# Neighbour graph attention with residual, then a top-two mixture of experts

A Trainium2 kernel in raw Bass, and a series of changes to it. Each change is traced through the code, then its result is given.

The kernel normalises the rows of x, gathers each row's neighbours eight at a time, and forms an attention-weighted sum, with further rounds in more_round for rows that have more neighbours. It then adds the projected result to x, routes each row to two experts, and scatters the normalised rows into one region of expert_in per expert. The expert stage works on tiles of 256 rows: the sync engine loads x_in, the tensor engine transposes it into psX and multiplies, the scalar and vector engines make the high and low parts and the hidden layer, and y_out is stored to expert_out at row n * T. GpSimd splits the weights of each expert and afterwards fetches the two expert rows of every token, which the vector engine mixes into x_all with the gates. Each engine runs its own program, and counting semaphores, many primed with starting credits, order the sharing of buffers between engines.

## The inputs

The reference program's inputs, by name, type and shape:

~~~text
x: float32 [4096, 256]
adj: bool [4096, 4096]
L0_gnn_Wq: float32 [256, 256]
L0_gnn_Wk: float32 [256, 256]
L0_gnn_Wv: float32 [256, 256]
L0_ffn_W_router: float32 [256, 8]
L0_ffn_W1: float32 [8, 256, 1024]
L0_ffn_b1: float32 [8, 1024]
L0_ffn_W2: float32 [8, 1024, 256]
L0_ffn_b2: float32 [8, 256]
~~~

## The kernel

This version passes the check below. Parts that the changes do not touch are left out, as marked.

~~~python
from contextlib import ExitStack
import numpy as np
import concourse.bass as bass
from concourse import mybir
F32 = mybir.dt.float32
F32R = mybir.dt.float32r
F16 = mybir.dt.float16
F8 = mybir.dt.float8e4
U8 = mybir.dt.uint8
U16 = mybir.dt.uint16
U32 = mybir.dt.uint32
I32 = mybir.dt.int32
ALU = mybir.AluOpType
ACT = mybir.ActivationFunctionType
AX = mybir.AxisListType
P = 128
N = 4096
C = 256
E = 8
H = 1024
EPS = 1e-5
NEG = -1e30
NT = N // P
CC = C // P
HC = H // P
GT = 4
NG = NT // GT
K = 8
QW = 1024
NQ = N // QW
CODE0 = 0x4000
T = 256
TS = T // P
MAX_TILES = 2 * N // T + E
REGION = N + T
def attention_and_experts(nc, x, adj, Wq, Wk, Wv, Wr, W1, b1, W2, b2, out):
    ctx = ExitStack()
    def sb(name, shape, dt, stack=ctx):
        return stack.enter_context(nc.sbuf_tensor(name, shape, dt))
    def ps(name, shape, dt, stack=ctx):
        return stack.enter_context(nc.psum_tensor(name, shape, dt))
    def sem(name):
        return ctx.enter_context(nc.semaphore(name))
    with ctx:
        xn_rows = nc.dram_tensor("xn_rows", (N, C), F32).ap()
        expert_in = nc.dram_tensor("expert_in", (E * REGION, C), F32).ap()
        expert_out = nc.dram_tensor("expert_out", ((MAX_TILES + 1) * T, C), F32).ap()
        x_all = sb("x_all", [P, NT, C], F32)
        ident = sb("ident", [P, P], F32)
        stats = sb("stats", [P, 2, 6], F32)
        mv = sb("mv", [P, NT, 2], F32)
        rstd = sb("rstd", [P, NT], F32)
        nr = sb("nr", [P, 2, NT], F32)
        wvT = sb("wvT", [P, CC, C], F32)
        wr = sb("wr", [P, CC, E], F32)
        b1T = sb("b1T", [P, E * HC], F32)
        b1e = sb("b1e", [P, 2, HC], F32)
        zero_rows = sb("zero_rows", [P, 1, C], F32)
        tri = sb("tri", [P, P], F32)
# ... lines 60 to 232 left out
        XL = NT // 4
        def wait_alone(eng, what, value):
            eng.wait_ge(what, value)
            if not isinstance(value, int):
                eng.sem_inc(passed[eng.engine], 1)
        block = ctx.enter_context(nc.Block())
        @block.sync
        def _(sp):
# ... lines 241 to 264 left out
            for e in range(E):
                end = sp.value_load(plan[0:1, 2, e:e + 1], min_val=0, max_val=E * REGION - T)
                sp.dma_start(expert_in[bass.ds(end, T), :].rearrange("(s p) c -> p s c", p=P), zero_rows[:].to_broadcast([P, TS, C])).then_inc(tails_zeroed, 16)
            sp.wait_ge(tails_zeroed, E * 16)
            for b in range(2):
                sp.wait_ge(scattered[b], 16 * 2 * GT * (NG // 2))
            sp.dma_start(b2_rows[:].rearrange("p e c -> p (e c)"), b2.rearrange("(a e) c -> a (e c)", a=1).to_broadcast([P, E * C])).then_inc(b2_loaded, 16)
            def tile_row(n):
                return sp.value_load(tile_rows[0:1, bass.ds(n, 1)], min_val=0, max_val=E * REGION - T)
            def load_tile(n, r):
                wait_alone(sp, x_ps, n + 1)
                sp.dma_start(x_in[:], expert_in[bass.ds(r, T), :].rearrange("(s p) c -> p s c", p=P)).then_inc(xin_loaded, 16)
            def store_tile(n):
                wait_alone(sp, yo_ready, n * TS + TS + TS)
                sp.dma_start(expert_out[bass.ds(n * T, T), :].rearrange("(s p) c -> p s c", p=P), y_out[:]).then_inc(yo_stored, 16)
            total = sp.value_load(plan[0:1, 3, 0:1], min_val=E, max_val=MAX_TILES)
            with sp.Fori(total, MAX_TILES + 1) as n:
                sp.dma_start(expert_out[bass.ds(n * T, T), :].rearrange("(s p) c -> p s c", p=P),
                             zero_rows[:].to_broadcast([P, TS, C])).then_inc(rest_zeroed, 16)
            load_tile(0, 0)
            with sp.Fori(1, total) as n:
                load_tile(n, tile_row(n))
                store_tile(n - 1)
            store_tile(total - 1)
            rest = sp.value_load(plan[0:1, 4, 0:1], min_val=1, max_val=MAX_TILES + 1)
            wait_alone(sp, rest_zeroed, rest * 16)
            sp.sem_inc(rest_known, 1)
            with sp.Fori(0, NG) as g:
                wait_alone(sp, mixed, g * GT + GT + GT)
                sp.dma_start(out_t[:, bass.ds(g * GT, GT), :], x_all[:, bass.ds(g * GT, GT), :]).then_inc(out_stored, 16)
            sp.wait_ge(out_stored, 16 * NG)
        @block.gpsimd
        def _(pool):
            pool.memset(ident[:], 0.0).then_inc(zeroed, 1)
            pool.iota(code_i[:], pattern=[[P, NT]], base=CODE0 - 0x400, channel_multiplier=1).then_inc(counted, 1)
            pool.wait_ge(zeroed, 1)
            pool.affine_select(out=ident[:], in_=ident[:], compare_op=ALU.not_equal, fill=1.0, base=0,
                               pattern=[[-1, P]], channel_multiplier=1).then_inc(ident_ready, 1)
            pool.memset(ones[:], 1.0).then_inc(zeroed, 1)
            pool.iota(iota_i[:, 0, :], pattern=[[1, E]], base=0, channel_multiplier=0).then_inc(route_consts, 1)
            pool.iota(iota_i[:, 1, :], pattern=[[REGION, E]], base=0, channel_multiplier=0).then_inc(route_consts, 1)
            pool.iota(tile_n[:], pattern=[[1, MAX_TILES]], base=0, channel_multiplier=0).then_inc(route_consts, 1)
            pool.wait_ge(zeroed, 2)
            pool.affine_select(out=tri[:], in_=ones[:], compare_op=ALU.is_gt, fill=0.0, base=0,
                               pattern=[[1, P]], channel_multiplier=-1).then_inc(route_consts, 1)
            pool.wait_ge(xn_stored, 64)
            def gather(t, u):
                wait_alone(pool, idx_ready, t + 1)
                wait_alone(pool, y_ps, t + 1)
                for k in range(K):
                    pool.indirect_dma_start(nbr[:, u, k, :], None, xn_rows,
                                            bass.IndirectOffsetOnAxis(ap=idx[:, u, k:k + 1], axis=0)).then_inc(gathered[u], 16)
            with pool.Fori(0, NG) as g:
                for u in range(GT):
                    gather(g * GT + u, u)
            pool.wait_ge(rounds_known, 1)
            with pool.Fori(0, NT) as t:
                r = pool.value_load(sched[0:1, 0, bass.ds(t, 1)], min_val=0, max_val=N // K)
                before = pool.value_load(sched[0:1, 1, bass.ds(t, 1)], min_val=0, max_val=NT * N // K)
                with pool.If(r > 0):
                    with pool.Fori(0, r) as i:
                        wait_alone(pool, more_idx, before + i + 1)
                        for k in range(K):
                            pool.indirect_dma_start(nbr[:, 0, k, :], None, xn_rows,
                                                    bass.IndirectOffsetOnAxis(ap=idx[:, 0, k:k + 1], axis=0)).then_inc(more_rows, 16)
            def scatter(g, b, half):
                wait_alone(pool, pos_ready, g + 1)
                for c in range(2):
                    for u in range(GT):
                        pool.indirect_dma_start(expert_in, bass.IndirectOffsetOnAxis(ap=pos[:, b, c, u:u + 1], axis=0),
                                                xg[:, b, u, :], None).then_inc(scattered[b], 16)
                pool.wait_ge(scattered[b], half * (32 * GT) + 32 * GT)
                pool.sem_inc(xg_free, 1)
# ... lines 338 to 340 left out
            def split_weights(e, b):
                wait_alone(pool, w_split, e * 2 + 2)
                pool.dma_start(w1_raw[:], W1[bass.ds(e, 1)].rearrange("a (k p) h -> p (a k) h", p=P)).then_inc(w_raw, 16)
                pool.dma_start(w2_raw[:], W2[bass.ds(e, 1)].rearrange("a (k p) c -> p (a k) c", p=P)).then_inc(w_raw, 16)
                wait_alone(pool, w_used, e + 1)
                wait_alone(pool, w_raw, e * 32 + 32)
                pool.tensor_copy(w1_hi[:, b], w1_raw[:]).then_inc(w_hi, 1)
                pool.tensor_copy(w2_hi[:, b], w2_raw[:]).then_inc(w_hi, 1)
                wait_alone(pool, w_hi, e * 2 + 2)
                pool.tensor_tensor(w1_lo[:, b], w1_raw[:], w1_hi[:, b].bitcast(F32), ALU.subtract).then_inc(w_split, 1)
                pool.tensor_tensor(w2_lo[:, b], w2_raw[:], w2_hi[:, b].bitcast(F32), ALU.subtract).then_inc(w_split, 1)
            pool.wait_ge(planned, 1)
            pool.sem_inc(w_split, 2)
            with pool.Fori(0, E // 2) as e:
                split_weights(e * 2, 0)
                split_weights(e * 2 + 1, 1)
            def fetch(g, b):
                wait_alone(pool, gpos_ready, g + 1)
                for u in range(GT):
                    wait_alone(pool, mixed, g * GT + u + 1)
                    for c in range(2):
                        pool.indirect_dma_start(e_rows[:, u, c, :], None, expert_out,
                                                bass.IndirectOffsetOnAxis(ap=gpos[:, b, c, u:u + 1], axis=0)).then_inc(results[u], 16)
            total = pool.value_load(plan[0:1, 3, 0:1], min_val=E, max_val=MAX_TILES)
            wait_alone(pool, yo_stored, total * 16 + 16)
            pool.wait_ge(rest_known, 1)
            with pool.Fori(0, NG // 2) as g:
                fetch(g * 2, 0)
                fetch(g * 2 + 1, 1)
        @block.vector
        def _(dve):
            dve.sem_inc(codes_used, 2)
            dve.sem_inc(sm_ready, 2)
            dve.memset(half16[:], 0.5).then_inc(half_ready, 1)
            dve.wait_ge(ident_ready, 1)
            dve.tensor_copy(ident16[:], ident[:]).then_inc(cast16, 1)
            dve.wait_ge(counted, 1)
            dve.tensor_copy(code_u[:], code_i[:]).then_inc(cast16, 1)
# ... lines 379 to 389 left out
            def chain(ins):
                nstep[0] += 1
                ins.then_inc(ln_step, 1)
                dve.wait_ge(ln_step, nstep[0])
# ... lines 394 to 400 left out
            for t in range(NT):
                dve.tensor_scalar(row_all[:, t, :], x_all[:, t, :], mv[:, t, 0:1], rstd[:, t:t + 1],
                                  ALU.subtract, ALU.mult).then_inc(xn_ready, 1)
            def shift(g):
                if not isinstance(g, int):
                    dve.wait_ge(deg_ps, g)
                dve.wait_ge(adj_loaded, g * 16 + 16)
                dve.tensor_scalar(adj_f8[:].bitcast(U32), adj_raw[:].bitcast(U32), 6, None,
                                  ALU.logical_shift_left).then_inc(adj_shifted, 1)
            FOUND = 3
            def extract(t, u):
# ... lines 412 to 418 left out
                bits = top[:, b, :].bitcast(U16)
                dve.tensor_scalar(idx[:, u, :], bits, float(CODE0), float(CODE0), ALU.max, ALU.subtract).then_inc(idx_ready, 1)
                dve.tensor_scalar(valid[:, b, :], bits, float(CODE0), None, ALU.is_ge).then_inc(found, 1)
                dve.wait_ge(found, t * FOUND + 2)
                dve.tensor_scalar(neg[:, b, :], valid[:, b, :], -NEG, NEG, ALU.mult, ALU.add).then_inc(found, 1)
            SCORED = K + 2
            def score(t, u, g):
# ... lines 426 to 428 left out
                for k in range(K):
                    dve.tensor_tensor_reduce(out=prod[:, k, :], in0=q_sb[:, b, :], in1=nbr[:, u, k, :], scale=1.0, scalar=0.0,
                                             op0=ALU.mult, op1=ALU.add, accum_out=s[:, b, k:k + 1]).then_inc(scored, 1)
                dve.wait_ge(scored, t * SCORED + K)
                dve.tensor_tensor(sv[:], s[:, b, :], valid[:, b, :], ALU.mult).then_inc(scored, 1)
                dve.wait_ge(scored, t * SCORED + K + 1)
                dve.tensor_tensor(sm[:, b, :], sv[:], neg[:, b, :], ALU.add).then_inc(scored, 1)
                dve.wait_ge(scored, t * SCORED + K + 2)
                dve.tensor_reduce(ml[:, b, 0:1], sm[:, b, :], AX.X, ALU.max, negate=True).then_inc(sm_ready, 1)
# ... lines 438 to 451 left out
            def planning(ins):
                plan_n[0] += 1
                ins.then_inc(plan_step, 1)
                dve.wait_ge(plan_step, plan_n[0])
# ... lines 456 to 469 left out
            MORE = 3 * NQ + 15
            def more_round(n):
                k = [0]
                def then(ins):
                    k[0] += 1
                    ins.then_inc(more_step, 1)
                    wait_alone(dve, more_step, n * MORE + k[0])
                wait_alone(dve, more_adj, n * 16 + 16)
                dve.tensor_scalar(adj_f8[:, :, 0:P].bitcast(U32), adj_raw[:, :, 0:P].bitcast(U32), 6, None,
                                  ALU.logical_shift_left).then_inc(more_shift, 1)
                flat = prod[:].rearrange("p k c -> p (k c)")
                all_q, below = flat[:, 0:QW], flat[:, QW:2 * QW]
                for q in range(NQ):
                    wait_alone(dve, more_codes, n * NQ + q + 1)
                    then(dve.tensor_copy(all_q, codes[:, q % 2, :]))
                    then(dve.scalar_tensor_tensor(below, all_q, run[:, 5:6], all_q, ALU.is_lt, ALU.mult))
                    then(dve.max(best[:, q * K:(q + 1) * K], below))
                then(dve.max(top[:, 0, :], best[:]))
                bits = top[:, 0, :].bitcast(U16)
                dve.tensor_scalar(idx[:, 0, :], bits, float(CODE0), float(CODE0), ALU.max, ALU.subtract).then_inc(more_idx, 1)
                then(dve.tensor_copy(run[:, 5:6], top[:, 0, K - 1:K]))
                then(dve.tensor_scalar(valid[:, 0, :], bits, float(CODE0), None, ALU.is_ge))
                then(dve.tensor_scalar(neg[:, 0, :], valid[:, 0, :], -NEG, NEG, ALU.mult, ALU.add))
                wait_alone(dve, more_rows, n * (16 * K) + 16 * K)
                wait_alone(dve, more_q, n + 1)
                for j in range(K):
                    ins = dve.tensor_tensor_reduce(out=prod[:, j, :], in0=q_sb[:, 0, :], in1=nbr[:, 0, j, :], scale=1.0, scalar=0.0,
                                                   op0=ALU.mult, op1=ALU.add, accum_out=s[:, 0, j:j + 1])
                then(ins)
                then(dve.tensor_tensor(sv[:], s[:, 0, :], valid[:, 0, :], ALU.mult))
                then(dve.tensor_tensor(sm[:, 0, :], sv[:], neg[:, 0, :], ALU.add))
                then(dve.tensor_reduce(run[:, 6:7], sm[:, 0, :], AX.X, ALU.max))
                then(dve.tensor_tensor(run[:, 7:8], run[:, 6:7], run[:, 0:1], ALU.max))
                then(dve.tensor_scalar(run[:, 2:3], run[:, 7:8], -1.0, None, ALU.mult))
                dve.drain().then_inc(more_m, 1)
                wait_alone(dve, more_p, n * 2 + 2)
                then(dve.tensor_copy(run[:, 0:1], run[:, 7:8]))
                then(dve.scalar_tensor_tensor(run[:, 1:2], run[:, 1:2], run[:, 4:5], run[:, 3:4], ALU.mult, ALU.add))
                wait_alone(dve, more_y, n + 1)
                then(dve.scalar_tensor_tensor(run_y, run_y, run[:, 4:5], psY[:, 0:C], ALU.mult, ALU.add))
                then(dve.drain())
                then(dve.drain())
                dve.drain().then_inc(more_free, 1)
                assert k[0] == MORE, k[0]
            dve.sem_inc(more_free, 1)
            dve.wait_ge(rounds_known, 1)
            with dve.Fori(0, NT) as t:
                r = dve.value_load(sched[0:1, 0, bass.ds(t, 1)], min_val=0, max_val=N // K)
                before = dve.value_load(sched[0:1, 1, bass.ds(t, 1)], min_val=0, max_val=NT * N // K)
                with dve.If(r > 0):
                    dve.memset(run[:, 0:1], NEG)
                    dve.memset(run[:, 1:2], 0.0)
                    dve.memset(run[:, 5:6], 65536.0)
                    dve.memset(run_y, 0.0)
                    dve.drain()
                    with dve.Fori(0, r) as i:
                        more_round(before + i)
                    dve.tensor_copy(y_all[:, bass.ds(t, 1), :].rearrange("p a c -> p (a c)"), run_y)
                    dve.tensor_copy(ml_all[:, bass.ds(t, 1), 1:2].rearrange("p a c -> p (a c)"), run[:, 1:2])
                    dve.drain()
            rl_n = [0]
            def link(ins):
                rl_n[0] += 1
                ins.then_inc(rl_step, 1)
                dve.wait_ge(rl_step, rl_n[0])
            dve.sem_inc(x2_ready, 2)
            dve.sem_inc(xg_free, 2)
            dve.sem_inc(lg_ready, 1)
            dve.wait_ge(route_consts, 4)
            dve.wait_ge(y_used, NT + 1)
# ... lines 540 to 546 left out
            ROUTE = 5 * GT + 15
            def row(a, t):
                return a[:, bass.ds(t, 1), :].rearrange("p a c -> p (a c)")
            def route(g, b):
                k = [0]
                def step(ins):
                    k[0] += 1
                    ins.then_inc(ln2_step, 1)
                    wait_alone(dve, ln2_step, g * ROUTE + k[0])
                for u in range(GT):
                    t = g * GT + u
                    wait_alone(dve, yT_ps, t + 1)
                    dve.tensor_scalar(yt[:, u % 2, :], row(y_all, t), rl[:, 0, bass.ds(t, 1)], None, ALU.mult).then_inc(yt_ready, 1)
                for u in range(GT):
                    t = g * GT + u
                    dve.wait_ge(proj_ps, t + 1 + 2)
                    dve.tensor_tensor(row(x_all, t), row(x_all, t), psPr[:, u % 2, 0:C], ALU.add).then_inc(x2_ready, 1)
                    wait_alone(dve, x2_ready, t + 1 + 2)
                    step(dve.bn_stats(st2[:, u, :], row(x_all, t)))
                for u in range(GT):
                    step(dve.bn_aggr(mv2[:, u, :], st2[:, u, :]))
                dve.tensor_scalar(rs2[:, 0], mv2[:, :, 1], EPS, None, ALU.add).then_inc(var_ready, 1)
                dve.wait_ge(std_ready, g + 1)
                step(dve.reciprocal(rs2[:, 2], rs2[:, 1]))
# ... lines 571 to 575 left out
                for u in range(GT):
                    t = g * GT + u
                    dve.tensor_scalar(xg[:, b, u, :], row(x_all, t), mv2[:, u, 0:1], rs2[:, 2, u:u + 1],
                                      ALU.subtract, ALU.mult).then_inc(xg_ready, 1)
                wait_alone(dve, lg_done, g * GT + GT + 2)
                dve.tensor_copy(lg[:].rearrange("p u e -> p (u e)"), psL[:, 0:GT * E]).then_inc(lg_ready, 1)
# ... lines 582 to 587 left out
                for c in range(2):
                    step(dve.tensor_tensor(oh[:, c], iota_f[:, 0, :].unsqueeze(1).to_broadcast([P, GT, E]),
                                           ef[:, :, c:c + 1].to_broadcast([P, GT, E]), ALU.is_equal))
                dve.tensor_tensor(oh[:, 2], oh[:, 0], oh[:, 1], ALU.add).then_inc(oh_ready, 1)
                dve.wait_ge(rank_ps, g + 1)
                step(dve.tensor_copy(row0[:, 0, :], row0[:, GT, :]))
# ... lines 594 to 617 left out
            link(dve.tensor_scalar(plan[:, 4], plan[:, 3], -1.0, float(MAX_TILES + 1), ALU.mult, ALU.add))
            link(dve.tensor_scalar(plan_f[:, 4], plan_f[:, 2], -float(T), float(REGION), ALU.mult, ALU.add))
            link(dve.tensor_copy(tile_f[:, 0], tile_n[:]))
            link(dve.tensor_scalar(tile_f[:, 1], tile_f[:, 0], float(T), None, ALU.mult))
            for e in range(1, E):
                link(dve.tensor_scalar(tile_f[:, 2], tile_f[:, 0], plan_f[0:1, 0, e:e + 1], plan_f[0:1, 4, e - 1:e], ALU.is_ge, ALU.mult))
                link(dve.tensor_tensor(tile_f[:, 1], tile_f[:, 1], tile_f[:, 2], ALU.add))
            link(dve.tensor_copy(out_f[:, 0], pos_all[:]))
            link(dve.tensor_copy(out_f[:, 1], pos_all[:]))
            for e in range(1, E):
                link(dve.tensor_scalar(out_s[:], out_f[:, 0], iota_f[:, 1, e:e + 1], plan_f[:, 4, e - 1:e], ALU.is_ge, ALU.mult))
                link(dve.tensor_tensor(out_f[:, 1], out_f[:, 1], out_s[:], ALU.subtract))
            link(dve.tensor_copy(pos_all[:], out_f[:, 1]))
            dve.tensor_copy(tile_rows[:], tile_f[:, 1]).then_inc(planned, 1)
            dve.wait_ge(d_exp, 1)
            link(dve.tensor_scalar(gates[:, 2], gates[:, 1], 1.0, None, ALU.add))
            link(dve.reciprocal(gates[:, 0], gates[:, 2]))
            link(dve.tensor_tensor(gates[:, 1], gates[:, 1], gates[:, 0], ALU.mult))
            dve.sem_inc(yo_ready, TS)
            dve.sem_inc(yo_stored, 16)
            dve.sem_inc(hl_ready, HC)
            dve.wait_ge(planned, 1)
            dve.wait_ge(b2_loaded, 16)
            def tiles(e):
                count = dve.value_load(plan[0:1, 0, bass.ds(e, 1)], min_val=1, max_val=N // T)
                before = dve.value_load(plan[0:1, 1, bass.ds(e, 1)], min_val=0, max_val=MAX_TILES)
                with dve.Fori(0, count) as i:
                    n = before + i
                    dve.wait_ge(xh_ready, n + 1)
                    dve.tensor_tensor(x_lo[:].rearrange("p k t -> p (k t)"), psX[:], x_hi[:].bitcast(F32).rearrange("p k t -> p (k t)"),
                                      ALU.subtract).then_inc(xl_ready, 1)
                    for hc in range(HC):
                        dve.wait_ge(hf_ready, n * HC + hc + 1 + 4)
                        dve.tensor_copy(h_hi[:, hc, :], h_f[:, hc, :]).then_inc(hh_ready, 1)
                        dve.wait_ge(hh_ready, n * HC + hc + 1)
                        dve.tensor_tensor(h_lo[:, hc, :], h_f[:, hc, :], h_hi[:, hc, :].bitcast(F32), ALU.subtract).then_inc(hl_ready, 1)
                    wait_alone(dve, yo_stored, n * 16 + 16)
                    for q in range(TS):
                        dve.wait_ge(e_ps, n * TS + q + 1)
                        dve.tensor_tensor(y_out[:, q, :], psE[:, q, 0:C], row(b2_rows, e), ALU.add).then_inc(yo_ready, 1)
            with dve.Fori(0, E) as e:
                tiles(e)
            dve.sem_inc(mixed, GT)
            def place(g, b):
                dve.tensor_copy(gpos[:, b], pos_all[:, :, bass.ds(g * GT, GT)]).then_inc(gpos_ready, 1)
            def mix(g, b):
                for u in range(GT):
                    t = g * GT + u
                    wait_alone(dve, results[u], g * 32 + 32)
                    dve.scalar_tensor_tensor(row(x_all, t), e_rows[:, u, 0, :], gates[:, 0, bass.ds(t, 1)], row(x_all, t),
                                             ALU.mult, ALU.add).then_inc(mix_step, 1)
                    wait_alone(dve, mix_step, t + 1)
                    dve.scalar_tensor_tensor(row(x_all, t), e_rows[:, u, 1, :], gates[:, 1, bass.ds(t, 1)], row(x_all, t),
                                             ALU.mult, ALU.add).then_inc(mixed, 1)
            place(0, 0)
            with dve.Fori(0, NG // 2 - 1) as g:
# ... lines 674 to 681 left out
        def _(pe):
# ... lines 683 to 690 left out
            for m in range(CC):
                for k in range(CC):
                    pe.transpose(psT[:, m * C + k * P:m * C + (k + 1) * P], wraw[:, 2, k, m * P:(m + 1) * P], ident[:])
            pe.transpose(psY[:, 0:E * HC], b1raw[:], ident[0:E * HC, 0:E * HC]).then_inc(w_t, 1)
            pe.wait_ge(half_ready, 1)
            pe.wait_ge(codediag_ready, 1)
            pe.wait_ge(w_sb, 3)
            def code(t, g, u, half):
                if u == 0 and half == 0:
                    wait_alone(pe, adj_shifted, g + 1)
                for q in range(half * NQ // 2, (half + 1) * NQ // 2):
                    wait_alone(pe, codes_used, t * NQ + q + 1)
                    for j in range(QW // P):
                        blk = q * (QW // P) + j
                        last = pe.matmul(codes[:, q % 2, j * P:(j + 1) * P], adj_f8[:].bitcast(F8)[:, blk, u * P:(u + 1) * P],
                                         codediag[:, blk, :], start=True, stop=True)
                    last.then_inc(codes_ready, 1)
            def degree(g, u):
                if u == 0 and not (isinstance(g, int) and g == 0):
                    wait_alone(pe, deg_copied, g)
                for blk in range(NT):
                    last = pe.matmul(psD[:, u:u + 1], adj_f8[:].bitcast(F8)[:, blk, u * P:(u + 1) * P], half16[:],
                                     start=(blk == 0), stop=(blk == NT - 1))
                if u == GT - 1:
                    last.then_inc(deg_ps, 1)
            def query(t):
                pe.wait_ge(xt_ready, t + 1)
                for k in range(CC):
                    last = pe.transpose(psT[:, k * P:(k + 1) * P], xt[:, k * P:(k + 1) * P], ident[:])
                last.then_inc(xT_ps, 1)
                pe.wait_ge(xT_ready, t + 1)
                if not isinstance(t, int) or t > 0:
                    pe.wait_ge(q_ready, t)
                for k in range(CC):
                    last = pe.matmul(psQ[:, 0:C], xT[:, k, :], wqk[:, k, :], start=(k == 0), stop=(k == CC - 1))
                last.then_inc(q_ps, 1)
            def weigh(t, u):
                for k in range(K):
                    pe.wait_ge(diag_ready, t * K + k + 1)
                    if k == 0:
                        pe.wait_ge(y_used, t + 1)
                    last = pe.matmul(psY[:, 0:C], diag[:, u % 2, k, :], nbr[:, u, k, :], start=(k == 0), stop=(k == K - 1))
                last.then_inc(y_ps, 1)
# ... lines 734 to 755 left out
            pe.wait_ge(y_used, NT + 1)
            pe.transpose(psT[0:NT, 0:P], deg_all[:], ident[:]).then_inc(deg_T, 1)
            pe.wait_ge(deg_max, 1)
            pe.transpose(psT[0:1, P:P + NT], rounds_f[:, 0:1], ident[0:NT, 0:NT]).then_inc(deg_row, 1)
            def more_round(n):
                wait_alone(pe, more_shift, n + 1)
                for q in range(NQ):
                    if q < 2:
                        wait_alone(pe, more_free, n + 1)
                    else:
                        wait_alone(pe, more_step, n * (3 * NQ + 15) + 3 * (q - 2) + 1)
                    for j in range(QW // P):
                        blk = q * (QW // P) + j
                        last = pe.matmul(codes[:, q % 2, j * P:(j + 1) * P], adj_f8[:].bitcast(F8)[:, blk, 0:P],
                                         codediag[:, blk, :], start=True, stop=True)
                    last.then_inc(more_codes, 1)
                wait_alone(pe, more_xt, n + 1)
                for k in range(CC):
                    last = pe.transpose(psT[:, k * P:(k + 1) * P], xt[:, k * P:(k + 1) * P], ident[:])
                last.then_inc(more_xTps, 1)
                wait_alone(pe, more_xT, n + 1)
                for k in range(CC):
                    last = pe.matmul(psQ[:, 0:C], xT[:, k, :], wqk[:, k, :], start=(k == 0), stop=(k == CC - 1))
                last.then_inc(more_qps, 1)
                wait_alone(pe, more_diag, n * K + K)
                for k in range(K):
                    last = pe.matmul(psY[:, 0:C], diag[:, 0, k, :], nbr[:, 0, k, :], start=(k == 0), stop=(k == K - 1))
                last.then_inc(more_y, 1)
# ... lines 784 to 794 left out
                def transposed(t, u):
                    pe.wait_ge(yt_ready, t + 1)
                    for k in range(CC):
                        last = pe.transpose(psYT[:, u % 2, k * P:(k + 1) * P], yt[:, u % 2, k * P:(k + 1) * P], ident[:])
                    last.then_inc(yT_ps, 1)
                def projected(t, u):
                    pe.wait_ge(yT_ready, t + 1)
                    wait_alone(pe, x2_ready, t + 1)
                    for k in range(CC):
                        last = pe.matmul(psPr[:, u % 2, 0:C], yT[:, u % 2, k * P:(k + 1) * P], wvT[:, k, :],
                                         start=(k == 0), stop=(k == CC - 1))
                    last.then_inc(proj_ps, 1)
# ... lines 807 to 811 left out
                def rows_transposed(t, u):
                    pe.wait_ge(xg_ready, t + 1)
                    for k in range(CC):
                        last = pe.transpose(psXT[:, u % 2, k * P:(k + 1) * P], xg[:, b, u, k * P:(k + 1) * P], ident[:])
                    last.then_inc(xg_ps, 1)
# ... lines 817 to 828 left out
                pe.wait_ge(oh_ready, g + 1)
                both = oh[:, 2].rearrange("p u e -> p (u e)")
                pe.matmul(psR[:, 0], tri[:], both, start=True, stop=True)
                pe.matmul(psR[:, 1], ones[:], both, start=True, stop=True).then_inc(rank_ps, 1)
            pe.wait_ge(route_consts, 4)
            with pe.Fori(0, NG // 2) as g:
                route(g * 2, 0)
                route(g * 2 + 1, 1)
            pe.sem_inc(w_used, 2)
            pe.sem_inc(x_ps, 1)
            pe.wait_ge(planned, 1)
            LAG = 3
            def tiles(e, b):
                wait_alone(pe, w_split, e * 2 + 2 + 2)
                count = pe.value_load(plan[0:1, 0, bass.ds(e, 1)], min_val=1, max_val=N // T)
                before = pe.value_load(plan[0:1, 1, bass.ds(e, 1)], min_val=0, max_val=MAX_TILES)
                with pe.Fori(0, count) as i:
                    n = before + i
                    wait_alone(pe, xin_loaded, n * 16 + 16)
                    for q in range(TS):
                        for k in range(CC):
                            last = pe.transpose(psX[:, k * T + q * P:k * T + (q + 1) * P], x_in[:, q, k * P:(k + 1) * P], ident[:])
                    last.then_inc(x_ps, 1)
                    wait_alone(pe, xl_ready, n + 1)
                    def first(hc):
                        wait_alone(pe, hf_ready, n * HC + hc + 1)
                        m = slice(hc * P, (hc + 1) * P)
                        for k in range(CC):
                            pe.matmul(psH[:, hc % 4, 0:T], w1_hi[:, b, k, m], x_hi[:, k, :], start=(k == 0), stop=False)
                            pe.matmul(psH[:, hc % 4, 0:T], w1_hi[:, b, k, m], x_lo[:, k, :], start=False, stop=False)
                            last = pe.matmul(psH[:, hc % 4, 0:T], w1_lo[:, b, k, m], x_hi[:, k, :], start=False, stop=(k == CC - 1))
                        last.then_inc(h_ps, 1)
                    def second(hc):
                        wait_alone(pe, hl_ready, n * HC + hc + 1 + HC)
                        if hc == 0:
                            wait_alone(pe, yo_ready, n * TS + TS)
                        for q in range(TS):
                            m = slice(q * P, (q + 1) * P)
                            pe.matmul(psE[:, q, 0:C], h_hi[:, hc, m], w2_hi[:, b, hc, :], start=(hc == 0), stop=False)
                            pe.matmul(psE[:, q, 0:C], h_hi[:, hc, m], w2_lo[:, b, hc, :], start=False, stop=False)
                            last = pe.matmul(psE[:, q, 0:C], h_lo[:, hc, m], w2_hi[:, b, hc, :], start=False, stop=(hc == HC - 1))
                            if hc == HC - 1:
                                last.then_inc(e_ps, 1)
                    for hc in range(HC + LAG):
                        if hc < HC:
                            first(hc)
                        if hc >= LAG:
                            second(hc - LAG)
                pe.drain().then_inc(w_used, 1)
            with pe.Fori(0, E // 2) as e:
                tiles(e * 2, 0)
                tiles(e * 2 + 1, 1)
        @block.scalar
        def _(act):
            act.sem_inc(y_used, 1)
            act.wait_ge(ln_step, 2 * NT + 1)
            act.activation(rstd[:], nr[:, 0], ACT.Sqrt).then_inc(rstd_sqrt, 1)
            act.wait_ge(w_t, 2)
            act.copy(wqk[:].rearrange("p k c -> p (k c)"), psQ[:]).then_inc(w_sb, 1)
            act.copy(wvT[:].rearrange("p k c -> p (k c)"), psT[:]).then_inc(w_sb, 1)
            act.copy(b1T[:], psY[:, 0:E * HC]).then_inc(w_sb, 1)
            def query(t, b):
                act.copy(xt[:], row_all[:, bass.ds(t, 1), :].rearrange("p a c -> p (a c)")).then_inc(xt_ready, 1)
                act.wait_ge(xT_ps, t + 1)
                act.copy(xT[:].rearrange("p k c -> p (k c)"), psT[:, 0:C]).then_inc(xT_ready, 1)
                act.wait_ge(q_ps, t + 1)
                act.wait_ge(sm_ready, t + 1)
                act.copy(q_sb[:, b, :], psQ[:, 0:C]).then_inc(q_ready, 1)
            def weigh(t, b):
                act.wait_ge(sm_ready, t + 1 + 2)
                act.activation(p[:, b, :], sm[:, b, :], ACT.Exp, bias=ml[:, b, 0:1], accum_out=ml[:, b, 1:2]).then_inc(p_ready, 1)
                act.wait_ge(p_ready, t + 1)
                for k in range(K):
                    act.activation(diag[:, b, k, :], ident[:], ACT.Copy, scale=p[:, b, k:k + 1]).then_inc(diag_ready, 1)
                act.copy(ml_all[:, bass.ds(t, 1), :].rearrange("p a c -> p (a c)"), ml[:, b, :])
                act.wait_ge(y_ps, t + 1 + GT)
                act.copy(y_all[:, bass.ds(t, 1), :].rearrange("p a c -> p (a c)"), psY[:, 0:C]).then_inc(y_used, 1)
            def degrees(g):
                act.wait_ge(deg_ps, g + 1)
                act.copy(deg_all[:, bass.ds(g * GT, GT)], psD[:, 0:GT]).then_inc(deg_copied, 1)
            act.wait_ge(xn_ready, NT)
            query(0, 0)
# ... lines 911 to 923 left out
            def more_round(t, n):
                wait_alone(act, more_free, n + 1)
                act.copy(xt[:], row_all[:, bass.ds(t, 1), :].rearrange("p a c -> p (a c)")).then_inc(more_xt, 1)
                wait_alone(act, more_xTps, n + 1)
                act.copy(xT[:].rearrange("p k c -> p (k c)"), psT[:, 0:C]).then_inc(more_xT, 1)
                wait_alone(act, more_qps, n + 1)
                act.copy(q_sb[:, 0, :], psQ[:, 0:C]).then_inc(more_q, 1)
                wait_alone(act, more_m, n + 1)
                act.activation(p[:, 0, :], sm[:, 0, :], ACT.Exp, bias=run[:, 2:3], accum_out=run[:, 3:4]).then_inc(more_p, 1)
                act.activation(run[:, 4:5], run[:, 0:1], ACT.Exp, bias=run[:, 2:3]).then_inc(more_p, 1)
                wait_alone(act, more_p, n * 2 + 2)
                for k in range(K):
                    act.activation(diag[:, 0, k, :], ident[:], ACT.Copy, scale=p[:, 0, k:k + 1]).then_inc(more_diag, 1)
            act.wait_ge(rounds_known, 1)
            with act.Fori(0, NT) as t:
# ... lines 939 to 943 left out
            def route(g):
                for u in range(GT):
                    t = g * GT + u
                    act.wait_ge(yT_ps, t + 1 + 2)
                    wait_alone(act, proj_ps, t + 1)
                    act.copy(yT[:, u % 2, :], psYT[:, u % 2, 0:C]).then_inc(yT_ready, 1)
                act.wait_ge(var_ready, g + 1)
                act.activation(rs2[:, 1], rs2[:, 0], ACT.Sqrt).then_inc(std_ready, 1)
                for u in range(GT):
                    t = g * GT + u
                    act.wait_ge(xg_ps, t + 1)
                    wait_alone(act, lg_done, t + 1)
                    act.copy(xgT[:, u % 2, :], psXT[:, u % 2, 0:C]).then_inc(xgT_ready, 1)
            with act.Fori(0, NG) as g:
                route(g)
            act.wait_ge(planned, 1)
            act.activation(gates[:, 1], d_all[:], ACT.Exp).then_inc(d_exp, 1)
            act.sem_inc(hf_ready, 4)
            def tiles(e, b):
                act.copy(b1e[:, b, :], b1T[:, bass.ds(e * HC, HC)]).then_inc(b1_moved, 1)
                wait_alone(act, b1_moved, e + 1)
                count = act.value_load(plan[0:1, 0, bass.ds(e, 1)], min_val=1, max_val=N // T)
                before = act.value_load(plan[0:1, 1, bass.ds(e, 1)], min_val=0, max_val=MAX_TILES)
                with act.Fori(0, count) as i:
                    n = before + i
                    act.wait_ge(x_ps, n + 1 + 1)
                    act.copy(x_hi[:].rearrange("p k t -> p (k t)"), psX[:]).then_inc(xh_ready, 1)
                    for hc in range(HC):
                        wait_alone(act, hl_ready, n * HC + hc + 1)
                        act.wait_ge(h_ps, n * HC + hc + 1)
                        act.activation(h_f[:, hc, :], psH[:, hc % 4, 0:T], ACT.Relu, bias=b1e[:, b, hc:hc + 1]).then_inc(hf_ready, 1)
            with act.Fori(0, E // 2) as e:
                tiles(e * 2, 0)
                tiles(e * 2 + 1, 1)
    return nc
_INS = ["x", "adj", "L0_gnn_Wq", "L0_gnn_Wk", "L0_gnn_Wv", "L0_ffn_W_router", "L0_ffn_W1", "L0_ffn_b1", "L0_ffn_W2", "L0_ffn_b2"]
def kernel(**inputs):
    import concourse.bacc as bacc
    from concourse.bass_utils import run_bass_kernel_spmd
    nc = bacc.Bacc("TRN2", target_bir_lowering=False, num_devices=1)
    arrays, args = {}, []
    for name in _INS:
        a = np.ascontiguousarray(inputs[name])
        arrays[f"in_{name}"] = a
        args.append(nc.dram_tensor(f"in_{name}", a.shape, mybir.dt.from_np(a.dtype), kind="ExternalInput").ap())
    out = nc.dram_tensor("out", (N, C), F32, kind="ExternalOutput").ap()
# ... lines 990 to 993 left out
~~~

## The check

Each version is built for the chip and then run in the instruction-level simulator with its race detector on. The run must end, and the outputs must be finite and agree with the reference within bounds. A version can fail by a data race (a PSUM bank conflict among them), a semaphore race, a deadlock, NaN or inf, wrong values, a read of memory that it has not written, or a refusal by the build. The simulator fills memory that was never written with NaN and refuses most reads of bytes that still belong to an earlier tile.

## Change 1, to the kernel above

~~~diff
--- before.py
+++ after.py
@@ -285,6 +285,7 @@
             with sp.Fori(1, total) as n:
                 load_tile(n, tile_row(n))
                 store_tile(n - 1)
+            load_tile(total, 0)
             store_tile(total - 1)
             rest = sp.value_load(plan[0:1, 4, 0:1], min_val=1, max_val=MAX_TILES + 1)
             wait_alone(sp, rest_zeroed, rest * 16)
@@ -638,23 +639,26 @@
             dve.sem_inc(hl_ready, HC)
             dve.wait_ge(planned, 1)
             dve.wait_ge(b2_loaded, 16)
+            def rest_of_x(n):
+                dve.wait_ge(xh_ready, n + 1)
+                dve.tensor_tensor(x_lo[:].rearrange("p k t -> p (k t)"), psX[:], x_hi[:].bitcast(F32).rearrange("p k t -> p (k t)"),
+                                  ALU.subtract).then_inc(xl_ready, 1)
             def tiles(e):
                 count = dve.value_load(plan[0:1, 0, bass.ds(e, 1)], min_val=1, max_val=N // T)
                 before = dve.value_load(plan[0:1, 1, bass.ds(e, 1)], min_val=0, max_val=MAX_TILES)
                 with dve.Fori(0, count) as i:
                     n = before + i
-                    dve.wait_ge(xh_ready, n + 1)
-                    dve.tensor_tensor(x_lo[:].rearrange("p k t -> p (k t)"), psX[:], x_hi[:].bitcast(F32).rearrange("p k t -> p (k t)"),
-                                      ALU.subtract).then_inc(xl_ready, 1)
                     for hc in range(HC):
                         dve.wait_ge(hf_ready, n * HC + hc + 1 + 4)
                         dve.tensor_copy(h_hi[:, hc, :], h_f[:, hc, :]).then_inc(hh_ready, 1)
                         dve.wait_ge(hh_ready, n * HC + hc + 1)
                         dve.tensor_tensor(h_lo[:, hc, :], h_f[:, hc, :], h_hi[:, hc, :].bitcast(F32), ALU.subtract).then_inc(hl_ready, 1)
+                    rest_of_x(n + 1)
                     wait_alone(dve, yo_stored, n * 16 + 16)
                     for q in range(TS):
                         dve.wait_ge(e_ps, n * TS + q + 1)
                         dve.tensor_tensor(y_out[:, q, :], psE[:, q, 0:C], row(b2_rows, e), ALU.add).then_inc(yo_ready, 1)
+            rest_of_x(0)
             with dve.Fori(0, E) as e:
                 tiles(e)
             dve.sem_inc(mixed, GT)
@@ -838,17 +842,20 @@
             pe.sem_inc(x_ps, 1)
             pe.wait_ge(planned, 1)
             LAG = 3
+            def rows_turned(n):
+                wait_alone(pe, xin_loaded, n * 16 + 16)
+                wait_alone(pe, xl_ready, n)
+                for q in range(TS):
+                    for k in range(CC):
+                        last = pe.transpose(psX[:, k * T + q * P:k * T + (q + 1) * P], x_in[:, q, k * P:(k + 1) * P], ident[:])
+                last.then_inc(x_ps, 1)
+            rows_turned(0)
             def tiles(e, b):
                 wait_alone(pe, w_split, e * 2 + 2 + 2)
                 count = pe.value_load(plan[0:1, 0, bass.ds(e, 1)], min_val=1, max_val=N // T)
                 before = pe.value_load(plan[0:1, 1, bass.ds(e, 1)], min_val=0, max_val=MAX_TILES)
                 with pe.Fori(0, count) as i:
                     n = before + i
-                    wait_alone(pe, xin_loaded, n * 16 + 16)
-                    for q in range(TS):
-                        for k in range(CC):
-                            last = pe.transpose(psX[:, k * T + q * P:k * T + (q + 1) * P], x_in[:, q, k * P:(k + 1) * P], ident[:])
-                    last.then_inc(x_ps, 1)
                     wait_alone(pe, xl_ready, n + 1)
                     def first(hc):
                         wait_alone(pe, hf_ready, n * HC + hc + 1)
@@ -872,6 +879,8 @@
                     for hc in range(HC + LAG):
                         if hc < HC:
                             first(hc)
+                        if hc == HC:
+                            rows_turned(n + 1)
                         if hc >= LAG:
                             second(hc - LAG)
                 pe.drain().then_inc(w_used, 1)
@@ -959,6 +968,10 @@
             act.wait_ge(planned, 1)
             act.activation(gates[:, 1], d_all[:], ACT.Exp).then_inc(d_exp, 1)
             act.sem_inc(hf_ready, 4)
+            def part_of_x(n):
+                act.wait_ge(x_ps, n + 1 + 1)
+                act.copy(x_hi[:].rearrange("p k t -> p (k t)"), psX[:]).then_inc(xh_ready, 1)
+            part_of_x(0)
             def tiles(e, b):
                 act.copy(b1e[:, b, :], b1T[:, bass.ds(e * HC, HC)]).then_inc(b1_moved, 1)
                 wait_alone(act, b1_moved, e + 1)
@@ -966,12 +979,11 @@
                 before = act.value_load(plan[0:1, 1, bass.ds(e, 1)], min_val=0, max_val=MAX_TILES)
                 with act.Fori(0, count) as i:
                     n = before + i
-                    act.wait_ge(x_ps, n + 1 + 1)
-                    act.copy(x_hi[:].rearrange("p k t -> p (k t)"), psX[:]).then_inc(xh_ready, 1)
                     for hc in range(HC):
                         wait_alone(act, hl_ready, n * HC + hc + 1)
                         act.wait_ge(h_ps, n * HC + hc + 1)
                         act.activation(h_f[:, hc, :], psH[:, hc % 4, 0:T], ACT.Relu, bias=b1e[:, b, hc:hc + 1]).then_inc(hf_ready, 1)
+                    part_of_x(n + 1)
             with act.Fori(0, E // 2) as e:
                 tiles(e * 2, 0)
                 tiles(e * 2 + 1, 1)
~~~

The change moves the transposes into psX and the making of x_hi and x_lo one tile ahead, and adds a closing load of x_in. Two things are to be checked: whether every read of x_hi and x_lo by first ends before part_of_x and rest_of_x rewrite them, and whether the counts of xin_loaded, x_ps, xh_ready and xl_ready meet every wait through the extra tile.

In tile n the tensor engine issues first(0) to first(7), 48 matmuls, and only at `if hc == HC:` calls `rows_turned(n + 1)`, whose last transpose raises x_ps to n + 3. part_of_x(n + 1) waits for that value before writing x_hi. rest_of_x(n + 1) waits for xh_ready of n + 2, which that copy raises, before writing x_lo. The Trainium skill's TensorE page states that matmuls end in program order, so every read by first has ended. psX itself is rewritten only after xl_ready of n + 1, when both readers of tile n are done.

load_tile, rows_turned, part_of_x and rest_of_x each run for 0 to total. xin_loaded ends at total * 16 + 16, x_ps at total + 2, xh_ready and xl_ready at total + 1; the first three equal their largest waits, and the largest wait on xl_ready is for total. The closing load needs x_ps of total + 1, given by rows_turned(total - 1), and stands before store_tile(total - 1), so it does not wait for the last tile's output. It rereads the rows of `load_tile(0, 0)`, and no first uses them.

Verdict: it passes the check.

Result: the version passed the check.

## Change 2, to the kernel above

~~~diff
--- before.py
+++ after.py
@@ -363,7 +363,6 @@
                                                 bass.IndirectOffsetOnAxis(ap=gpos[:, b, c, u:u + 1], axis=0)).then_inc(results[u], 16)
             total = pool.value_load(plan[0:1, 3, 0:1], min_val=E, max_val=MAX_TILES)
             wait_alone(pool, yo_stored, total * 16 + 16)
-            pool.wait_ge(rest_known, 1)
             with pool.Fori(0, NG // 2) as g:
                 fetch(g * 2, 0)
                 fetch(g * 2 + 1, 1)
@@ -506,7 +505,7 @@
                 then(dve.tensor_copy(run[:, 0:1], run[:, 7:8]))
                 then(dve.scalar_tensor_tensor(run[:, 1:2], run[:, 1:2], run[:, 4:5], run[:, 3:4], ALU.mult, ALU.add))
                 wait_alone(dve, more_y, n + 1)
-                then(dve.scalar_tensor_tensor(run_y, run_y, run[:, 4:5], psY[:, 0:C], ALU.mult, ALU.add))
+                then(dve.scalar_tensor_tensor(run_y[:], run_y[:], run[:, 4:5], psY[:, 0:C], ALU.mult, ALU.add))
                 then(dve.drain())
                 then(dve.drain())
                 dve.drain().then_inc(more_free, 1)
~~~

The change removes the GpSimd wait on rest_known before the fetch loop, and writes run_y as run_y[:] in the accumulation of more_round. Two things are to be checked: whether run_y[:] names the same elements as run_y, and whether the zero writes counted by rest_zeroed are ordered before every read of expert_out in fetch.

`run_y` is passed bare to `dve.memset(run_y, 0.0)` and is accumulated against `psY[:, 0:C]`, so it is already an access pattern of 128 partitions by 256 columns. `[:]` takes the full range of its first dimension and leaves the second whole. Offset, steps and counts are unchanged, and the memset, accumulation and copy name the same elements.

The sync engine issues the zero writes, to rows total * T up to 10495, before `load_tile(0, 0)`. GpSimd enters fetch once yo_stored is total * 16 + 16: the starting 16 and 16 from every store, the last included. Issue order would not settle this. Zero writes and stores both have 128 as slowest dimension, so each uses all 16 DMA engines, and the Trainium skill's DMA page states that an engine's semaphore increment lands only after that engine's earlier writes. The zeros have landed. The rows are also disjoint: pos_all has lost the shifts `plan_f[:, 4, e - 1:e]` that tile_rows adds, so gpos names rows of tiles below total.

Verdict: it passes the check.

Result: the version passed the check.

## Change 3, to the kernel above

~~~diff
--- before.py
+++ after.py
@@ -44,7 +44,7 @@
     with ctx:
         xn_rows = nc.dram_tensor("xn_rows", (N, C), F32).ap()
         expert_in = nc.dram_tensor("expert_in", (E * REGION, C), F32).ap()
-        expert_out = nc.dram_tensor("expert_out", ((MAX_TILES + 1) * T, C), F32).ap()
+        expert_out = nc.dram_tensor("expert_out", (E * REGION, C), F32).ap()
         x_all = sb("x_all", [P, NT, C], F32)
         ident = sb("ident", [P, P], F32)
         stats = sb("stats", [P, 2, 6], F32)
~~~

The change declares expert_out with E * REGION rows in place of (MAX_TILES + 1) * T rows. Two things are to be checked: whether the row numbers in gpos still name the rows that store_tile writes at n * T, and whether all of expert_out that the indirect reads in fetch count as reading has been written by store_tile or the zero writes.

A row of expert_out is C elements in both declarations, so row r keeps its offset. store_tile writes rows n * T to n * T + 255, and load_tile takes the same tile from `tile_rows`, which is n * T plus the shifts `plan_f[0:1, 4, e - 1:e]` of all earlier experts. The vector engine subtracts those same shifts, `plan_f[:, 4, e - 1:e]`, from pos_all before place copies it into gpos. A token at row j of tile n thus gets row n * T + j, where its result was stored. The declared height enters none of these lines.

The tensor grows from 10496 rows to 34816, the height that expert_in already has. Zero writes still end at row 10495, so 24320 rows are never written. Each indirect read in fetch moves one row per partition, the row that `gpos[:, b, c, u:u + 1]` names. Those rows belong to tiles below total, so they stay under 40 * 256 = 10240, and store_tile has written them. The wait on yo_stored of total * 16 + 16 still orders every store before the reads.

Verdict: it passes the check.

Result: the version passed the check.
